# A change to a kernel

A Trainium2 kernel in raw Bass. Each change is traced through the code before it is run; then its result is given, and at the end why.

## The kernel

This version passes the check below. Parts that the changes do not touch are left out, as marked.

~~~python
from contextlib import ExitStack
import concourse.bass as bass
from concourse import mybir
ALU = mybir.AluOpType
ACT = mybir.ActivationFunctionType
AX = mybir.AxisListType
F32 = mybir.dt.float32
F16 = mybir.dt.float16
I32 = mybir.dt.int32
U32 = mybir.dt.uint32
P = 128
EPS = 1e-5
REL = 8
WA, WA_LOG2 = 16, 4
WR, WR_LOG2 = 64, 6
REGS = 32
POOL_SHARE = (2, 5)
FIELDS = 8
AHEAD = 4
FX = 1024.0
ROWS_FIRST = 8
EARLY = 3
class Mark:
    def __init__(self, sem):
        self.sem, self.n = sem, 0
    def up(self, by=1):
        self.n += by
        return self.n
def turn_table(nb, solo):
    pieces, freed, at = [], [("act", 0)] * 6, {"act": 0, "dve": 0}
    for i in range(nb):
        for j0, n in [(i, 1)] + [(j, min(8, nb - j)) for j in range(i + 1, nb, 8)]:
            k = len(pieces)
            pa, pb = 2 * k % 6, (2 * k + 1) % 6
            p = dict(i=i, j0=j0, n=n, pa=pa, pb=pb, free_a=freed[pa], free_b=freed[pb])
            p["a"] = "dve" if k + 1 > solo and (j0 == i or (k + 1) % 3 == 0) else "act"
            at[p["a"]] += 1
            freed[pa] = (p["a"], at[p["a"]])
# ... lines 39 to 46 left out
def gnn_stack(nc, io, out):
    N, D = io["x"].shape
    E = io["src"].shape[0]
    NB = -(-N // P)
    NP = NB * P
    FULL = N // P
    TAILN = N - FULL * P
    T = -(-E // P)
    TB = -(-T // P)
    TFULL = (E // P) // P
    TROWS = E // P - TFULL * P
    TREST = E - (E // P) * P
    TLAST = T - TFULL * P
    NWA = -(-N // WA)
    JA = T + NWA - 1
    JR = T + -(-N // WR) - 1
    H = io["L3_gnn_W1"].shape[2]
    HB = H // P
    CH = 512
    NCH = -(-NP // CH)
    chunk = [(c * CH, min(CH, NP - c * CH)) for c in range(NCH)]
    quads = [range(b, min(b + 4, NB)) for b in range(0, NB, 4)]
    NQ = len(quads)
    G = WR * REL // P
    GN = P // REL
    NW4 = NB * P // WR
    WPB = P // WR
    RR = REL + 1
    GB = WPB * G
    ctx = ExitStack()
    with ctx:
        def sem(name):
            return ctx.enter_context(nc.semaphore(name))
        def sb(name, shape, dt, where=None):
            return (where or ctx).enter_context(nc.sbuf_tensor(name, shape, dt))
        banks = ctx.enter_context(nc.psum_tensor("banks", [P, 8, CH], F32))
        bank = [banks[:, i, :] for i in range(8)]
        pair = [banks[:, 2 * i:2 * i + 2, :].rearrange("p a b -> p (a b)") for i in range(4)]
        ident = sb("ident", [P, P], F32)
# ... lines 86 to 100 left out
        scr_w = nc.dram_tensor("scr_windows", [1, JR], I32, kind="Internal").ap()
        scr_i = nc.dram_tensor("scr_index", [P, 2, JR], I32, kind="Internal").ap()
        scr_c = nc.dram_tensor("scr_code", [P, JR], F32, kind="Internal").ap()
        table1 = nc.dram_tensor("table1", [NP, 2 * D], F16, kind="Internal").ap()
        table2 = nc.dram_tensor("table2", [NP * REL, 2 * D], F16, kind="Internal").ap()
        ROW_NAMES = ["L0_gnn_b1", "L0_gnn_g1", "L0_gnn_beta1", "L0_gnn_b2", "L0_gnn_g2", "L0_gnn_beta2",
                     "L0_gnn_b3", "L0_gnn_g3", "L0_gnn_beta3", "L1_gnn_b", "L3_gnn_b2"]
        ROW = {name: rows[:, k, :] for k, name in enumerate(ROW_NAMES)}
        COL_NAMES = ["L2_gnn_b1", "L2_gnn_g1", "L2_gnn_beta1", "L2_gnn_b2", "L2_gnn_g2", "L2_gnn_beta2"]
        COL = {name: colp[:, k:k + 1] for k, name in enumerate(COL_NAMES)}
# ... lines 111 to 114 left out
        def carve(shape, dt=F32):
            n = 1
            for k in shape[1:]:
                n *= k
            v = flat[0:shape[0], carved[0]:carved[0] + n]
            carved[0] += n
            shape = list(shape)
            if dt == F16:
                shape[-1] *= 2
            if dt != F32:
                v = v.bitcast(dt)
            if len(shape) == 3:
                v = v.rearrange("p (a b) -> p a b", b=shape[2])
            if len(shape) == 4:
                v = v.rearrange("p (a b c) -> p a b c", b=shape[2], c=shape[3])
            assert carved[0] <= NB * NP // 2
            return v
        nlo = zT[:, 0:JA]
        code = zT[:, JA:2 * JA]
        NWORD = -(-JA // FIELDS)
        NGATE = -(-JA // 4)
# ... lines 136 to 148 left out
        S_LO, S_HI, TYPE, D_LO, D_HI, TILE = 0, 1, 2, (3, 5), (4, 6), 7
        piece = carve([P, 8, TB, P // 2], F16)
        NPICK = 5
# ... lines 152 to 162 left out
        LG = 4
        NLO, NHI, NWIN = 8, 8, 8
        AHEAD_LO, AHEAD_HI = 5, 6
        NC = NB * WA
        NG_LO = -(-JA // LG)
        own = ExitStack()
        iota = sb("iota", [P, NC], F16, own)
        minus_iota = sb("minus_iota", [P, P], F16, own)
        lo_hot = sb("lo_hot", [P, NLO, LG, P], F16, own)
        hi_hot = sb("hi_hot", [P, NHI, NC], F16, own)
        own.close()
        dense = ExitStack()
        split = sb("split", [P, NB, 2, D], F16, dense)
        hT = split[:, :, :, :].rearrange("p b s d -> p (b s d)").bitcast(F32)
        weights = sb("weights", [P, 7, D], F32, dense)
        deg = sb("deg", [P, NB], F32, dense)
        dinv = sb("dinv", [P, NB], F32, dense)
        W_NAMES = ["L0_gnn_W1", "L0_gnn_W2", "L0_gnn_W3", "L1_gnn_W", "L2_gnn_W1", "L2_gnn_W2"]
        WT = {name: weights[:, k, :] for k, name in enumerate(W_NAMES)}
        dense.close()
        rel = ExitStack()
        carved[0] = 0
        NG = 6
        NPAIR = 3
        sums = carve([P, NW4, G, D + 1])
        gath = carve([P, NG, D + 1], F16)
        hot = carve([P, NG, G * P // 2], F16)
        iota_r = carve([P, G * P // 2], F16)
        index = carve([P, 2, JR], I32)
        code_r = carve([P, JR])
        win = carve([1, JR], I32)
        place = carve([P, REL, P])
        inv = carve([P, NW4 * G])
        w1 = carve([P, RR * H])
        w2 = carve([P, HB * RR * D])
        w1_r = w1.rearrange("p (r o) -> p r o", o=H)
        w2_r = w2.rearrange("p (h r d) -> p h r d", r=RR, d=D)
        ones_all = carve([P, P])
        parts = carve([P, 2, REL * 2, D // 2], F16)
        w1p = sb("w1p", [P, 2, RR, H], F16, rel)
        w2p = w1.bitcast(F16).rearrange("p (q h r d) -> p q h r d", q=2, h=HB, r=RR)
        rowT = w2.bitcast(F16).rearrange("p (s q r n) -> p s q r n", s=2, q=2, r=RR)
        hTp = sb("hTp", [P, 2, 2, HB, P], F16, rel)
        h32 = sb("h32", [P, HB, P], F32, rel)
        bound = sb("bound", [P, 16], F32, rel)
        boundi = sb("boundi", [P, 4], I32, rel)
        scales = sb("scales", [P, 2, 4], F32, rel)
        unscale = sb("unscale", [P, 8], F32, rel)
        rel.close()
        adj_ctx.close()
        sums_g = sums[:, :, :, :].rearrange("p w g d -> p (w g) d")
        sq1, sqr = zT[:, 0:RR * H], zT[:, RR * H:RR * H + HB * D]
        sq2 = w1p.rearrange("p q r o -> p (q r o)").bitcast(F32)[:, 0:HB * REL * D]
        sqb = h32[:, 0, 0:HB]
        root_out = znode
        PRODUCTS = ((1, 0), (0, 1), (0, 0))
        W2C = REL * D
        assert W2C == 2 * CH
        x_in, param_in, prev_in, plan_out, weight_in = (
            sem(n) for n in ("x_in", "param_in", "prev_in", "plan_out", "weight_in"))
# ... lines 223 to 226 left out
        PARAMS = 16 * (len(ROW_NAMES) + len(COL_NAMES) + HB + 1)
        const_set, cleared, own_dve, own_act, own_pool = (
            sem(n) for n in ("const_set", "cleared", "own_dve", "own_act", "own_pool"))
# ... lines 230 to 242 left out
        pre_split, split_hi, split_lo, summed, z_act, projected, proj_read, normed, norm_act, norm_dve = (
            sem(n) for n in ("pre_split", "split_hi", "split_lo", "summed", "z_act", "projected", "proj_read",
                             "normed", "norm_act", "norm_dve"))
        w_turned, w_set, eps_set = (sem(n) for n in ("w_turned", "w_set", "eps_set"))
        mlp_sum, mlp_out, mlp_scale, mlp_relu, mlp_turned, x_added = (
            sem(n) for n in ("mlp_sum", "mlp_out", "mlp_scale", "mlp_relu", "mlp_turned", "x_added"))
        rel_set, place_set, ones_set, sums_zero = (sem(n) for n in ("rel_set", "place_set", "ones_set", "sums_zero"))
        hot_set, scattered, accumulated = (sem(n) for n in ("hot_set", "scattered", "accumulated"))
        squared, square_sum, bound_set, bound_root, scale_set, w_high, w_low = (
            sem(n) for n in ("squared", "square_sum", "bound_set", "bound_root", "scale_set", "w_high", "w_low"))
        row_scaled, row_turned, row_high, row_low, x_turned, x_high, x_low = (
            sem(n) for n in ("row_scaled", "row_turned", "row_high", "row_low", "x_turned", "x_high", "x_low"))
        hid_sum, hid_relu, hid_high, hid_low, tab_sum, root_sum, tab_high, tab_low, root_read, root_ready = (
            sem(n) for n in ("hid_sum", "hid_relu", "hid_high", "hid_low", "tab_sum", "root_sum", "tab_high", "tab_low",
                             "root_read", "root_ready"))
        placed, place_read = sem("placed"), sem("place_read")
        PICKS = [(0, a0, min(CH, JA - a0)) for a0 in range(0, JA, CH)]
        NADJ = len(PICKS)
        PICKS += [(1, a0, min(CH, JR - a0)) for a0 in range(0, JR, CH)]
        NREL = len(PICKS) - NADJ
        SUMS_OF = ({0: [S_LO], 1: [S_HI], 2: [D_LO[0], D_HI[0]], 3: [TILE]},
                   {0: [S_LO, S_HI], 1: [TYPE], 2: [D_LO[1], D_HI[1]], 3: [TILE]})
        def by_pool(g):
            return g * POOL_SHARE[0] % POOL_SHARE[1] < POOL_SHARE[0]
        def steps_of(g):
            return range(g * LG, min((g + 1) * LG, JA))
        pool_groups = [g for g in range(NG_LO) if by_pool(g)]
        low_at, made = {}, {True: 0, False: 0}
        for g in range(NG_LO):
            made[by_pool(g)] += len(steps_of(g))
            low_at[g] = made[by_pool(g)]
        TURNS = [turn_table(NB, 0), turn_table(NB, 18)]
        AGG = {"L0_1": 0, "L0_2": 1, "L0_3": 2, "L1": 3, "L2": 4}
        def flip(v, n):
            return v[:, 0:n * P].rearrange("p (n q) -> p n q", q=P)
        def bcast(row, n):
            return row.unsqueeze(1).broadcast_to([P, n, D])
        def percol(col):
            return col.unsqueeze(2).broadcast_to([P, col.shape[1], D])
        SQUARES = []
        SQUARES.append(("W1", bank[6], [sq1[:, c:c + H] for c in range(0, RR * H, H)]))
# ... lines 284 to 288 left out
        NB_ODD, NB_EVEN = NB // 2, NB - NB // 2
        LATE = 4 * EARLY
        LATE_ODD = NB_ODD - LATE // 2
        NORM_ACT_LAST = 2 * LATE_ODD + NB_ODD + LATE_ODD + NB_ODD
        NORM_DVE_LAST = 2 * (NB - LATE_ODD) + NB + NB_EVEN + (NB - LATE_ODD) + NB_EVEN
# ... lines 294 to 296 left out
        def _(e):
# ... lines 298 to 326 left out
            for k, name in enumerate(W_NAMES):
                e.dma_start(weights[:, k, :], io[name]).then_inc(weight_in, 16)
            e.wait_ge(summed, NCH * 5)
            e.wait_ge(plan_out, 48 * NREL)
            e.dma_start(index[:, :, :], scr_i).then_inc(list_in, 16)
            e.dma_start(code_r[:, :], scr_c).then_inc(list_in, 16)
            e.dma_start(win[:, :], scr_w).then_inc(list_in, 16)
            e.dma_start(w1_r[:, 0:REL, :], io["L3_gnn_W1"].rearrange("r k o -> k r o")).then_inc(l3_in, 16)
            e.dma_start(w1_r[:, REL, :], io["L3_gnn_root1"]).then_inc(l3_in, 16)
            for h in range(HB):
                e.dma_start(w2_r[:, h, 0:REL, :],
                            io["L3_gnn_W2"][:, h * P:h * P + P, :].rearrange("r k o -> k r o")).then_inc(l3_in, 16)
            e.dma_start(w2_r[:, :, REL, :], io["L3_gnn_root2"].rearrange("(h k) o -> k h o", k=P)).then_inc(l3_in, 16)
            for i, quad in enumerate(quads):
                q0, q1 = quad[0], quad[-1] + 1
# ... lines 342 to 344 left out
            for nb in range(NB):
                s = nb % 2
                e.wait_ge(tab_low, 2 * nb + 2)
                e.dma_start(table2[nb * P * REL:(nb + 1) * P * REL, :].rearrange("(p r) f -> p (r f)", r=REL),
                            parts[:, s, :, :].rearrange("p r d -> p (r d)")).then_inc(table2_out[s], 16)
            n_dve, n_act = 0, 0
            for i, quad in enumerate(quads):
# ... lines 352 to 366 left out
        def _(e):
# ... lines 368 to 390 left out
            for j in range(JA):
# ... lines 392 to 397 left out
                if j % LG == 0:
                    e.wait_ge(low_pool if by_pool(g) else low_dve, low_at[g])
                if j % 2 == 0:
                    e.wait_ge(high, min(j + 2, JA))
# ... lines 402 to 405 left out
            def turn(t):
                pieces, freed = TURNS[t], {"act": back_act[t], "dve": back_dve[t]}
                def count(b):
                    last = [p for p in pieces if p["i"] == b][-1]["row_done"]
                    e.wait_ge(back_act[t], last["act"])
                    if last["dve"]:
                        e.wait_ge(back_dve[t], last["dve"])
                    for h in range(NB):
                        m = e.matmul(bank[7][:, b:b + 1], adj[:, h, b * P:b * P + P], ones16[:, :],
                                     start=(h == 0), stop=(h == NB - 1))
                    if b == NB - 1:
                        m.then_inc(counted[t], 1)
                for p in pieces:
                    i, j0, n = p["i"], p["j0"], p["n"]
                    if j0 == i and i:
                        counts_due = i - 1
                    for who, value in (p["free_a"], p["free_b"]):
                        if value:
                            e.wait_ge(freed[who], value)
                    va, vb = bank[p["pa"]].bitcast(F16), bank[p["pb"]].bitcast(F16)
                    for m in range(n):
                        j = j0 + m
                        w = e.transpose(va[:, m * P:m * P + P], adj[:, i, j * P:j * P + P], ident16[:, :])
                    if j0 != i:
                        for m in range(n):
                            j = j0 + m
                            w = e.transpose(vb[:, m * P:m * P + P], adj[:, j, i * P:i * P + P], ident16[:, :])
                    w.then_inc(turned[t], 1)
                    if j0 + n == NB and i:
                        count(i - 1)
                count(NB - 1)
# ... lines 437 to 461 left out
            def project(a, i):
                W = WT[f"L0_gnn_W{a + 1}"] if a < 3 else weights[:, 6, :]
                if a == 3 and i == 0:
                    e.wait_ge(w_set, 1)
                e.wait_ge(z_act, NCH * a + i + 1)
                for b in quads[i]:
                    m = e.matmul(bank[i][:, b % 4 * P:b % 4 * P + P], zT[:, b * P:b * P + P], W, start=True, stop=True)
                m.then_inc(projected, 1)
            def first_mlp(a, c):
                c0, n = chunk[c]
                e.wait_ge(z_act, NCH * a + c + 1)
                e.matmul(bank[c][:, 0:n], WT["L2_gnn_W1"], zT[:, c0:c0 + n], start=True, stop=True).then_inc(mlp_sum, 1)
# ... lines 474 to 486 left out
            e.wait_ge(degree_read[1], 1)
            e.transpose(bank[7][:, 0:P], WT["L1_gnn_W"], ident[:, :]).then_inc(w_turned, 1)
            aggregate(3, project)
            e.wait_ge(eps_set, 1)
# ... lines 491 to 496 left out
            e.wait_ge(mlp_relu, 4)
            for b in range(NB):
                m = e.transpose(bank[b // 4 % 7][:, b % 4 * P:b % 4 * P + P], cur[:, b * P:b * P + P], ident[:, :])
                if b % 4 == 3 or b == NB - 1:
                    m.then_inc(mlp_turned, 1)
            def scatter(which):
                base = which * JR
                for j in range(JR):
                    s = j % NG
                    uses = which * (-(-(JR - s) // NG)) + j // NG + 1
                    e.wait_ge(gathered[s], 16 * uses)
                    e.wait_ge(hot_set, base + j + 1)
                    if j >= NPAIR:
                        e.wait_ge(accumulated, base + j - NPAIR + 1)
                    ps = pair[j % NPAIR]
                    for g in range(G):
                        for q, (a, b) in enumerate([(D, 2 * D + 1), (0, D)]):
                            m = e.matmul(ps[:, g * CH // 2:g * CH // 2 + b - a], hot[:, s, g * P:g * P + P],
                                         gath[:, s, a:b], start=(q == 0), stop=(q == 1), skip_group_check=True)
                    m.then_inc(scattered, 1)
                    if which == 0 and j >= REGS:
                        between(j - REGS)
            starts = [0, RR, 14, 16, 24]
            bits = {starts[i] + p: (i, p) for i, (_, _, pieces) in enumerate(SQUARES) for p in range(len(pieces))}
            def between(t):
                if t in bits:
                    i, p = bits[t]
                    _, to, pieces = SQUARES[i]
                    if t == 0:
                        e.wait_ge(squared, 4)
                        e.wait_ge(ones_set, 1)
                    if p == 0 and i >= 2:
                        e.wait_ge(bound_set, {2: 2, 3: 1, 4: 3}[i])
                    v = pieces[p]
                    e.matmul(to[:, 0:v.shape[1]], ones_all[:, :], v, start=(p == 0), stop=(p == len(pieces) - 1),
                             skip_group_check=True).then_inc(square_sum, 1)
            def turn_rows(nb):
                g0 = nb * GB
                for h in range(2):
                    e.wait_ge(row_scaled, nb + 1)
                    if nb:
                        e.wait_ge(row_low, 2 * (nb - 1) + h + 1)
                    for q in range(4):
                        m = e.transpose(bank[h][:, q * P:q * P + P], sums_g[:, g0 + 4 * h + q, 0:D], ident[:, :])
                    m.then_inc(row_turned, 1)
                if nb:
                    e.wait_ge(x_low, nb)
                e.transpose(bank[2][:, 0:P], xres[:, nb, :], ident[:, :]).then_inc(x_turned, 1)
            def hidden(nb):
                s = nb % 2
                e.wait_ge(row_low, 2 * nb + 2)
                e.wait_ge(x_low, nb + 1)
                if nb:
                    e.wait_ge(hid_relu, HB * nb)
                for o in range(HB):
                    for i, (wq, zq) in enumerate(PRODUCTS):
                        for r in range(RR):
                            m = e.matmul(bank[3][:, o * P:o * P + P], w1p[:, wq, r, o * P:o * P + P], rowT[:, s, zq, r, :],
                                         start=(i == 0 and r == 0), stop=(i == 2 and r == RR - 1), skip_group_check=True)
                m.then_inc(hid_sum, 1)
# ... lines 557 to 587 left out
            scatter(1)
            e.wait_ge(place_set, WPB * P // WR)
            for nb in range(NB):
                g0, c = nb * GB, nb % 4
# ... lines 592 to 599 left out
        def _(e):
            e.memset(ident[:, :], 0.0).then_inc(const_set, 1)
            e.wait_ge(const_set, 1)
            e.affine_select(out=ident[:, :], in_=ident[:, :], compare_op=ALU.not_equal, fill=1.0, base=0,
                            pattern=[[-1, P]], channel_multiplier=1).then_inc(const_set, 1)
            e.wait_ge(const_set, 2)
            e.tensor_copy(ident16[:, :], ident[:, :]).then_inc(const_set, 1)
            e.memset(ones_row[:, :], 1.0).then_inc(const_set, 1)
            e.memset(ones16[:, :], 1.0).then_inc(const_set, 1)
# ... lines 609 to 614 left out
            e.iota(iota[:, :], pattern=[[1, NC]], base=0, channel_multiplier=0,
                   allow_small_or_imprecise_dtypes=True).then_inc(iotas_set, 1)
            e.iota(minus_iota[:, :], pattern=[[-1, P]], base=0, channel_multiplier=0,
                   allow_small_or_imprecise_dtypes=True).then_inc(iotas_set, 1)
            e.wait_ge(iotas_set, 2)
            e.wait_ge(planned, NADJ)
            for g in pool_groups:
                if g >= NLO:
                    e.wait_ge(crossed, (g - NLO + 1) * LG)
                for j in steps_of(g):
                    k = j % LG
                    e.tensor_scalar(lo_hot[:, g % NLO, k, :], minus_iota[:, :], nlo[:, j:j + 1], None,
                                    ALU.is_equal).then_inc(low_pool, 1)
            e.wait_ge(x_top, 1)
            e.partition_all_reduce(small[:, 7:8], small[:, 6:7], P, bass.bass_isa.ReduceOp.max).then_inc(x_max, 1)
            e.wait_ge(summed, NCH * 5)
            e.memset(gath[:, :, :], 1.0).then_inc(rel_set, 1)
            e.iota(iota_r[:, :], pattern=[[1, G * P]], base=0, channel_multiplier=0,
                   allow_small_or_imprecise_dtypes=True).then_inc(rel_set, 1)
            e.memset(place[:, :, :], 0.0).then_inc(own_pool, 1)
            e.wait_ge(own_pool, 1)
            for a in range(0, P, WR):
                for w in range(WPB):
                    e.tensor_copy(place[a:a + WR, w * G:(w + 1) * G, w * WR:(w + 1) * WR],
                                  ident[a:a + WR, a:a + WR].unsqueeze(1).broadcast_to([WR, G, WR])).then_inc(place_set, 1)
                    e.wait_ge(place_set, a // WR * WPB + w + 1)
            e.memset(ones_all[:, :], 1.0).then_inc(ones_set, 1)
            e.memset(sums[:, :, :, :], 0.0).then_inc(sums_zero, 1)
            def gather(which, table):
                base = which * JR
                for j in range(JR):
                    s = j % NG
                    if base + j >= NG:
                        e.wait_ge(scattered, base + j - NG + 1 if j >= NG else base)
                    e.indirect_dma_start(
                        gath[:, s, 0:2 * D], None, table,
                        bass.IndirectOffsetOnAxis(ap=index[:, which, j:j + 1].bitcast(U32), axis=0)).then_inc(gathered[s], 16)
            e.wait_ge(list_in, 48)
            e.wait_ge(rel_set, 2)
            e.wait_ge(table1_out, 16 * NQ)
            gather(0, table1)
            for nb in range(NB):
                e.wait_ge(row_turned, 2 * nb + 2)
                e.memset(sums_g[:, nb * GB:(nb + 1) * GB, :], 0.0).then_inc(sums_zero, 1)
            for s in range(2):
                e.wait_ge(table2_out[s], 16 * ((NB - s + 1) // 2))
            gather(1, table2)
        @block.scalar
        def _(e):
            for k, name in enumerate(ROW_NAMES):
                e.dma_start(rows[:, k, :],
                            io[name].rearrange("(a d) -> a d", a=1).broadcast_to([P, D])).then_inc(param_in, 16)
            for k, name in enumerate(COL_NAMES):
                e.dma_start(colp[:, k:k + 1], io[name].rearrange("(d a) -> d a", a=1)).then_inc(param_in, 16)
            for h in range(HB):
                e.dma_start(colp[:, 8 + h:9 + h],
                            io["L3_gnn_b1"][h * P:h * P + P].rearrange("(d a) -> d a", a=1)).then_inc(param_in, 16)
            e.dma_start(colp[:, 10:11],
                        io["L2_gnn_eps"].rearrange("(a d) -> a d", a=1).broadcast_to([P, 1])).then_inc(param_in, 16)
            dst2 = io["dst"][0:(E // P) * P].rearrange("(t e) -> t e", e=P)[:, P - 1:P]
            e.wait_ge(cleared, 4)
# ... lines 676 to 713 left out
            def turn(t):
                for k, p in enumerate(TURNS[t]):
                    i, j0, n = p["i"], p["j0"], p["n"]
                    if "act" in (p["a"], p["b"]):
                        e.wait_ge(turned[t], k + 1)
                    if p["a"] == "act":
                        e.activation(adj[:, j0:j0 + n, i * P:i * P + P], flip(bank[p["pa"]].bitcast(F16), n),
                                     ACT.Copy).then_inc(back_act[t], 1)
                    if p["b"] == "act":
                        e.activation(adj[:, i, j0 * P:(j0 + n) * P], bank[p["pb"]].bitcast(F16)[:, 0:n * P],
                                     ACT.Copy).then_inc(back_act[t], 1)
            def sqrt(n):
                e.wait_ge(var_set, roots.n + 1)
                e.activation(root[:, 1, 0:n], root[:, 0, 0:n], ACT.Sqrt).then_inc(root_set, 1)
                roots.up()
            def split_high(src, quad, scale):
                q0, q1 = quad[0], quad[-1] + 1
                e.activation(split[:, q0:q1, 0, :], src[:, q0:q1, :],
                             ACT.Copy if isinstance(scale, float) else ACT.Identity, scale=scale).then_inc(split_hi, 1)
                splits.up()
            def z_rows(a, chunks, unscale_):
                func = ACT.Copy if isinstance(unscale_, float) else ACT.Identity
                for c in chunks:
                    c0, n = chunk[c]
                    e.wait_ge(summed, NCH * a + c + 1)
                    e.activation(zT[:, c0:c0 + n], bank[c][:, 0:n], func, scale=unscale_).then_inc(z_act, 1)
            def normalize(dst, src, quad):
                for b in quad:
                    if b % 2:
                        e.activation(dst[:, b, :], src[:, b, :], ACT.Identity, bias=nmr[:, b:b + 1],
                                     scale=rstd[:, b:b + 1]).then_inc(norm_act, 1)
                        normals.up()
# ... lines 746 to 824 left out
            e.activation(sqb, colp[:, 8:8 + HB], ACT.Square).then_inc(squared, 1)
            e.activation(sqr.rearrange("p (h d) -> p h d", d=D), w2_r[:, :, REL, :], ACT.Square).then_inc(squared, 1)
            e.activation(sq2.rearrange("p (h c) -> p h c", h=HB), w2_r[:, :, 0:REL, :].rearrange("p h r d -> p h (r d)"),
                         ACT.Square).then_inc(squared, 1)
            e.wait_ge(bound_set, 6)
            e.activation(bound[:, 12:16], bound[:, 8:12], ACT.Sqrt).then_inc(bound_root, 1)
            e.wait_ge(scale_set, 1)
# ... lines 832 to 836 left out
            def turn_rows(nb):
                s = nb % 2
                for h in range(2):
                    v = bank[h][:, :].rearrange("p (r n) -> p r n", n=WR)
                    hi = rowT[:, s, 0, 0:REL, h * WR:(h + 1) * WR]
                    e.wait_ge(row_turned, 2 * nb + h + 1)
                    if h == 0 and nb >= 2:
                        e.wait_ge(hid_sum, nb - 1)
                    e.activation(hi, v, ACT.Copy).then_inc(row_high, 1)
                e.wait_ge(x_turned, nb + 1)
                e.activation(rowT[:, s, 0, REL, :], bank[2][:, 0:P], ACT.Copy, scale=FX).then_inc(x_high, 1)
            def hidden(nb):
                s = nb % 2
                e.wait_ge(hid_sum, nb + 1)
                if nb:
                    e.wait_ge(hid_low, nb)
                for o in range(HB):
                    e.activation(h32[:, o, :], bank[3][:, o * P:o * P + P], ACT.Relu, bias=unscale[:, 4 + o:5 + o],
                                 scale=unscale[:, 0:1]).then_inc(hid_relu, 1)
                e.wait_ge(hid_relu, HB * (nb + 1))
                if nb >= 2:
                    e.wait_ge(root_sum, nb - 1)
                e.activation(hTp[:, s, 0, :, :], h32[:, :, :], ACT.Copy).then_inc(hid_high, 1)
            def table_rows(nb):
                s = nb % 2
                for y in range(2):
                    rows2 = parts[:, s, 8 * y:8 * y + 8, :].rearrange("p (r q) d -> p r q d", q=2)
                    e.wait_ge(tab_sum, 2 * nb + y + 1)
                    if nb >= 2 and y == 0:
                        e.wait_ge(table2_out[s], 16 * (nb // 2))
                    e.activation(rows2[:, :, 0, :], bank[4 + y].rearrange("p (r d) -> p r d", d=D), ACT.Identity,
                                 scale=unscale[:, 2:3]).then_inc(tab_high, 1)
# ... lines 869 to 882 left out
        def _(e):
# ... lines 884 to 901 left out
            def low_high(v, lo, hi):
                e.wait_ge(own_dve, own.n)
                e.tensor_scalar(v_i[:, 1, :, :], v, P - 1, None, ALU.bitwise_and).then_inc(own_dve, 1)
                a = own.up()
                e.wait_ge(own_dve, a)
                e.tensor_copy(piece[:, lo, :, :], v_i[:, 1, :, :]).then_inc(own_dve, 1)
                own.up()
                e.tensor_tensor(piece[:, hi, :, :], v, v_i[:, 1, :, :], ALU.subtract).then_inc(own_dve, 1)
                own.up()
# ... lines 911 to 946 left out
            def expand(c):
                k, a0, n = PICKS[c]
                W = (WA, WR)[k]
                sets = bank[4 * (c % 2):4 * (c % 2) + 4]
                st = steps[:, a0:a0 + n]
                PLACE, GE, IN, WIN, X, Y = (exp_f[:, i, 0:n] for i in range(6))
# ... lines 953 to 1036 left out
            def high_hot(j):
                if j < JA:
                    if j >= NHI:
                        e.wait_ge(crossed, j - NHI + 1)
                    e.tensor_scalar(hi_hot[:, j % NHI, :], iota[:, :], code[:, j:j + 1], None,
                                    ALU.is_equal).then_inc(high, 1)
            def low_hots(g):
                if g < NG_LO and not by_pool(g):
                    if g >= NLO:
                        e.wait_ge(crossed, (g - NLO + 1) * LG)
                    for j in steps_of(g):
                        e.tensor_scalar(lo_hot[:, g % NLO, j % LG, :], minus_iota[:, :], nlo[:, j:j + 1], None,
                                        ALU.is_equal).then_inc(low_dve, 1)
# ... lines 1050 to 1065 left out
            def turn(t):
                for k, p in enumerate(TURNS[t]):
                    i, j0, n = p["i"], p["j0"], p["n"]
                    if "dve" in (p["a"], p["b"]):
                        e.wait_ge(turned[t], k + 1)
                    if p["a"] == "dve":
                        e.tensor_copy(adj[:, j0:j0 + n, i * P:i * P + P],
                                      flip(bank[p["pa"]].bitcast(F16), n)).then_inc(back_dve[t], 1)
                    if p["b"] == "dve":
                        e.tensor_copy(adj[:, i, j0 * P:(j0 + n) * P],
                                      bank[p["pb"]].bitcast(F16)[:, 0:n * P]).then_inc(back_dve[t], 1)
            def take_degrees(t):
                e.wait_ge(counted[t], 1)
                e.tensor_copy(deg[:, :], bank[7][:, 0:NB]).then_inc(degree_read[t], 1)
                e.wait_ge(degree_read[t], 1)
# ... lines 1081 to 1095 left out
            def stats_of(src, quad, at):
                for b in quad:
                    e.wait_ge(own_dve, at[b])
                    e.bn_stats(stats[:, b, :], src[:, b, :]).then_inc(own_dve, 1)
                    own.up()
                e.wait_ge(own_dve, own.n)
                for b in quad:
                    e.bn_aggr(mv[:, b, :], stats[:, b, :]).then_inc(own_dve, 1)
                    own.up()
            def norm_params(b0=0, b1=NB):
                e.wait_ge(own_dve, own.n)
                rsqrt(rstd[:, b0:b1], mv[:, b0:b1, 1], EPS)
                e.scalar_tensor_tensor(out=nmr[:, b0:b1], in0=mv[:, b0:b1, 0], scalar=-1.0, in1=rstd[:, b0:b1],
                                       op0=ALU.mult, op1=ALU.mult).then_inc(normed, 1)
                e.wait_ge(normed, norms.up())
            def normalize(dst, src, quad, both=True):
                for b in quad:
                    if b % 2 and both:
                        normal_acts.up()
                    else:
                        e.tensor_scalar(dst[:, b, :], src[:, b, :], rstd[:, b:b + 1], nmr[:, b:b + 1], ALU.mult,
                                        ALU.add).then_inc(norm_dve, 1)
                        normals.up()
            def split_low(src, quad, scale):
                q0, q1 = quad[0], quad[-1] + 1
                e.wait_ge(split_hi, highs.up())
                e.scalar_tensor_tensor(out=split[:, q0:q1, 1, :], in0=src[:, q0:q1, :], scalar=scale,
                                       in1=split[:, q0:q1, 0, :], op0=ALU.mult, op1=ALU.subtract).then_inc(split_lo, 1)
                lows.up()
            def power_scale(k, top):
                e.wait_ge(own_dve, own.n)
                e.tensor_scalar(small[:, k:k + 1], top, 2.0 ** -100, 2.0 ** 110, ALU.max, ALU.min).then_inc(own_dve, 1)
                e.wait_ge(own_dve, own.up())
                e.tensor_scalar(smalli[:, 0:1], small[:, k:k + 1].bitcast(I32), 0x7F800000, None,
                                ALU.bitwise_and).then_inc(own_dve, 1)
                e.wait_ge(own_dve, own.up())
                e.tensor_scalar(small[:, k + 1:k + 2], smalli[:, 0:1].bitcast(F32), 2.0 ** -14, None,
                                ALU.mult).then_inc(own_dve, 1)
                e.wait_ge(own_dve, own.up())
                e.reciprocal(small[:, k:k + 1], small[:, k + 1:k + 2]).then_inc(own_dve, 1)
                own.up()
# ... lines 1137 to 1208 left out
                if layer < 3:
                    for i in range(EARLY):
                        split_low(znode, quads[i], scale)
                for i in range(NQ - 2, NQ):
                    stats_of(znode, quads[i], ats[i - NQ + 2])
                norm_params(LATE, NB)
                for i in range(EARLY, NQ):
                    relu_rows(layer, i)
                    if layer < 3:
                        split_low(znode, quads[i], scale)
            turn(1)
            take_degrees(1)
            e.wait_ge(w_turned, 1)
            e.tensor_copy(weights[:, 6, :], bank[7][:, 0:P]).then_inc(w_set, 1)
            norm_params()
            for quad in quads:
                normalize(xres, znode, quad)
                e.wait_ge(norm_act, normal_acts.n)
                e.wait_ge(norm_dve, normals.n)
                split_low(xres, quad, FX)
            def with_bias(i):
                at, quad = {}, quads[i]
                e.wait_ge(projected, projections.up())
                for b in quad:
                    e.scalar_tensor_tensor(out=znode[:, b, :], in0=ROW["L1_gnn_b"], scalar=deg[:, b:b + 1],
                                           in1=bank[i][:, b % 4 * P:b % 4 * P + P], op0=ALU.mult,
                                           op1=ALU.add).then_inc(own_dve, 1)
                    e.wait_ge(own_dve, own.up())
                    v = e.tensor_tensor(znode[:, b, :], znode[:, b, :], xres[:, b, :], ALU.add)
                    if b == quad[-1]:
                        v.then_inc(proj_read, 1)
                        e.wait_ge(proj_read, reads.up())
                    else:
                        v.then_inc(own_dve, 1)
                        own.up()
                    at[b] = own.n
                return at
            for i in range(EARLY):
                stats_of(znode, quads[i], with_bias(i))
# ... lines 1248 to 1252 left out
            ats = [with_bias(i) for i in range(NQ - 2, NQ)]
            e.tensor_scalar(weights[:, 6, :], ident[:, :], colp[:, 10:11], FX, ALU.mult, ALU.mult).then_inc(eps_set, 1)
            e.wait_ge(norm_dve, normals.n)
            for i in range(EARLY):
# ... lines 1257 to 1287 left out
                                bank[i % 7][:, 0:n * P].rearrange("p (b d) -> p b d", d=P), ALU.add).then_inc(own_dve, 1)
                own.up()
            a = own.n
            for quad in quads:
                stats_of(xres, quad, {b: a for b in quad})
            norm_params()
            for quad in quads:
                normalize(xres, xres, quad)
                e.wait_ge(norm_act, normal_acts.n)
                e.wait_ge(norm_dve, normals.n)
                split_low(xres, quad, FX)
            def one_hot(which, j):
                s, base = j % NG, which * JR
                if base + j >= NG:
                    e.wait_ge(scattered, base + j - NG + 1 if j >= NG else base)
                e.tensor_scalar(hot[:, s, :], iota_r[:, :], code_r[:, j:j + 1], None, ALU.is_equal).then_inc(hot_set, 1)
            def relation_sums(which, factor):
                base = which * JR
                for j in range(AHEAD):
                    one_hot(which, j)
                for j in range(JR):
                    ps = pair[j % NPAIR]
                    if j % REGS == 0:
                        n = min(REGS, JR - j)
                        e.load(regs[0:n], win[0:1, j:j + n])
                    e.wait_ge(scattered, base + j + 1)
                    if j:
                        e.wait_ge(accumulated, base + j)
                    c = e.snap(regs[j % REGS], min_val=0, max_val=NW4 - 1)
                    a = sums[:, bass.ds(c, 1), :, :].rearrange("p o g d -> p (o g) d")
                    e.tensor_tensor(a, a, ps[:, :].rearrange("p (g d) -> p g d", g=G)[:, :, 0:D + 1],
                                    ALU.add).then_inc(accumulated, 1)
                    if j + AHEAD < JR:
                        one_hot(which, j + AHEAD)
                    if which == 0 and j >= REGS:
                        between(j - REGS)
                cnt = sums[:, :, :, D].rearrange("p w g -> p (w g)")
                e.wait_ge(accumulated, base + JR)
                e.tensor_scalar(inv[:, :], cnt, 1.0, None, ALU.max).then_inc(own_dve, 1)
                e.wait_ge(own_dve, own.up())
                e.reciprocal(inv[:, :], inv[:, :]).then_inc(own_dve, 1)
                e.wait_ge(own_dve, own.up())
                e.tensor_scalar(inv[:, :], inv[:, :], factor, None, ALU.mult).then_inc(own_dve, 1)
                e.wait_ge(own_dve, own.up())
            SUMMED = {}
# ... lines 1333 to 1336 left out
            def between(t):
                if t == 10:
                    e.wait_ge(square_sum, SUMMED["W1"])
                    e.tensor_reduce(bound[:, 8:9], bank[6][:, 0:H], AX.X, ALU.add).then_inc(bound_set, 1)
                elif t == 12:
                    e.wait_ge(square_sum, SUMMED["B1"])
                    e.tensor_reduce(bound[:, 1:2], bank[7][:, 0:HB], AX.X, ALU.add).then_inc(bound_set, 1)
                elif t == 13:
                    e.wait_ge(bound_set, 2)
                    e.scalar_tensor_tensor(out=bound[:, 2:3], in0=bound[:, 8:9], scalar=float(RR * D), in1=bound[:, 1:2],
                                           op0=ALU.mult, op1=ALU.add).then_inc(own_dve, 1)
# ... lines 1348 to 1353 left out
                elif t in (19, 21):
                    q = (t - 19) // 2
                    e.tensor_reduce(bound[:, 5 + q:6 + q], bank[7 - q][:, :], AX.X, ALU.add).then_inc(bound_set, 1)
                elif t == 26:
                    e.wait_ge(square_sum, SUMMED["R2"])
                    e.tensor_reduce(bound[:, 7:8], bank[7][:, 0:HB * D], AX.X, ALU.add).then_inc(bound_set, 1)
                elif t == 27:
                    e.wait_ge(bound_set, 5)
                    e.tensor_reduce(bound[:, 10:11], bound[:, 5:8], AX.X, ALU.add).then_inc(own_dve, 1)
                    own.up()
# ... lines 1364 to 1371 left out
                elif t == 30:
                    e.wait_ge(own_dve, own.n)
                    e.tensor_tensor(bound[:, 11:12], bound[:, 9:10], bound[:, 0:1], ALU.mult).then_inc(bound_set, 1)
                elif t == 32:
                    e.wait_ge(bound_root, 1)
# ... lines 1377 to 1420 left out
            def scale_rows(nb):
                g0 = nb * GB
                e.tensor_tensor(sums_g[:, g0:g0 + GB, 0:D], sums_g[:, g0:g0 + GB, 0:D],
                                inv[:, g0:g0 + GB].unsqueeze(2).broadcast_to([P, GB, D]), ALU.mult).then_inc(row_scaled, 1)
            e.wait_ge(sums_zero, 1)
            e.wait_ge(list_in, 48)
            e.wait_ge(rel_set, 2)
            relation_sums(0, 1.0)
            def turn_rows(nb):
                s = nb % 2
                for h in range(2):
                    v = bank[h][:, :].rearrange("p (r n) -> p r n", n=WR)
                    hi, lo = (rowT[:, s, q, 0:REL, h * WR:(h + 1) * WR] for q in range(2))
                    e.wait_ge(row_high, 2 * nb + h + 1)
                    e.tensor_tensor(lo, v, hi, ALU.subtract).then_inc(row_low, 1)
                e.wait_ge(x_high, nb + 1)
                e.scalar_tensor_tensor(out=rowT[:, s, 1, REL, :], in0=bank[2][:, 0:P], scalar=FX, in1=rowT[:, s, 0, REL, :],
                                       op0=ALU.mult, op1=ALU.subtract).then_inc(x_low, 1)
            def hidden(nb):
                s = nb % 2
                e.wait_ge(hid_high, nb + 1)
                e.tensor_tensor(hTp[:, s, 1, :, :], h32[:, :, :], hTp[:, s, 0, :, :], ALU.subtract).then_inc(hid_low, 1)
            def table_rows(nb):
                s = nb % 2
                for y in range(2):
                    rows2 = parts[:, s, 8 * y:8 * y + 8, :].rearrange("p (r q) d -> p r q d", q=2)
                    e.wait_ge(tab_high, 2 * nb + y + 1)
                    e.scalar_tensor_tensor(out=rows2[:, :, 1, :], in0=bank[4 + y].rearrange("p (r d) -> p r d", d=D),
                                           scalar=unscale[:, 2:3], in1=rows2[:, :, 0, :], op0=ALU.mult,
                                           op1=ALU.subtract).then_inc(tab_low, 1)
                e.wait_ge(root_sum, nb + 1)
                e.scalar_tensor_tensor(out=root_out[:, nb, :], in0=bank[6][:, 0:P], scalar=unscale[:, 1:2],
                                       in1=ROW["L3_gnn_b2"], op0=ALU.mult, op1=ALU.add).then_inc(root_read, 1)
# ... lines 1454 to 1487 left out
_INS = ['x', 'src', 'dst', 'edge_type_8'] + [f"L0_gnn_{p}{i}" for i in (1, 2, 3) for p in ("W", "b", "g", "beta")] + \
# ... lines 1489 to 1491 left out
def kernel(**inputs):
# ... lines 1493 to 1498 left out
    for name in _INS:
        a = _np.ascontiguousarray(inputs[name])
        arrays[f"in_{name}_dram"] = a
        io[name] = nc.dram_tensor(f"in_{name}_dram", a.shape, _mybir.dt.from_np(a.dtype), kind="ExternalInput").ap()
    x = arrays["in_x_dram"]
    out = nc.dram_tensor("out_0_dram", x.shape, _mybir.dt.from_np(x.dtype), kind="ExternalOutput").ap()
# ... lines 1505 to 1508 left out
~~~

## The check

Each version is built for the chip and then run in the instruction-level simulator with its race detector on. The run must end, and the outputs must be finite and agree with the reference within bounds. A version can fail by a data race, a semaphore race, a deadlock, NaN or inf, wrong values, a read of memory that it has not written, or a refusal by the build. The simulator fills memory that was never written with NaN and refuses most reads of bytes that still belong to an earlier tile.

## Change 1, to the kernel above

~~~diff
--- before.py
+++ after.py
@@ -16,7 +16,7 @@
 REGS = 32
 POOL_SHARE = (2, 5)
 FIELDS = 8
-AHEAD = 4
+AHEAD = 6
 FX = 1024.0
 ROWS_FIRST = 8
 EARLY = 3
@@ -182,27 +182,27 @@
         dense.close()
         rel = ExitStack()
         carved[0] = 0
-        NG = 6
-        NPAIR = 3
+        NG, NH = 12, 8
+        PAIR_FROM = 128
         sums = carve([P, NW4, G, D + 1])
         gath = carve([P, NG, D + 1], F16)
-        hot = carve([P, NG, G * P // 2], F16)
+        hot = carve([P, NH, G * P // 2], F16)
         iota_r = carve([P, G * P // 2], F16)
         index = carve([P, 2, JR], I32)
         code_r = carve([P, JR])
         win = carve([1, JR], I32)
-        place = carve([P, REL, P])
         inv = carve([P, NW4 * G])
         w1 = carve([P, RR * H])
         w2 = carve([P, HB * RR * D])
         w1_r = w1.rearrange("p (r o) -> p r o", o=H)
         w2_r = w2.rearrange("p (h r d) -> p h r d", r=RR, d=D)
+        parts = carve([P, 2, REL * 2, D // 2], F16)
         ones_all = carve([P, P])
-        parts = carve([P, 2, REL * 2, D // 2], F16)
         w1p = sb("w1p", [P, 2, RR, H], F16, rel)
         w2p = w1.bitcast(F16).rearrange("p (q h r d) -> p q h r d", q=2, h=HB, r=RR)
         rowT = w2.bitcast(F16).rearrange("p (s q r n) -> p s q r n", s=2, q=2, r=RR)
         hTp = sb("hTp", [P, 2, 2, HB, P], F16, rel)
+        place = sb("place", [P, REL, P], F32, rel)
         h32 = sb("h32", [P, HB, P], F32, rel)
         bound = sb("bound", [P, 16], F32, rel)
         boundi = sb("boundi", [P, 4], I32, rel)
@@ -262,6 +262,11 @@
         NREL = len(PICKS) - NADJ
         SUMS_OF = ({0: [S_LO], 1: [S_HI], 2: [D_LO[0], D_HI[0]], 3: [TILE]},
                    {0: [S_LO, S_HI], 1: [TYPE], 2: [D_LO[1], D_HI[1]], 3: [TILE]})
+        def pair_of(which, j):
+            if which == 0 and j < PAIR_FROM:
+                return j % 3, j - 3
+            j0 = 0 if which else PAIR_FROM
+            return (j - j0) % 4, j - 4 if which or j >= PAIR_FROM + 4 else PAIR_FROM - 1
         def by_pool(g):
             return g * POOL_SHARE[0] % POOL_SHARE[1] < POOL_SHARE[0]
         def steps_of(g):
@@ -506,12 +511,15 @@
                     uses = which * (-(-(JR - s) // NG)) + j // NG + 1
                     e.wait_ge(gathered[s], 16 * uses)
                     e.wait_ge(hot_set, base + j + 1)
-                    if j >= NPAIR:
-                        e.wait_ge(accumulated, base + j - NPAIR + 1)
-                    ps = pair[j % NPAIR]
+                    k, emptied = pair_of(which, j)
+                    if which == 0 and j == PAIR_FROM:
+                        e.wait_ge(bound_set, 6)
+                    if emptied >= 0:
+                        e.wait_ge(accumulated, base + emptied + 1)
+                    ps = pair[k]
                     for g in range(G):
                         for q, (a, b) in enumerate([(D, 2 * D + 1), (0, D)]):
-                            m = e.matmul(ps[:, g * CH // 2:g * CH // 2 + b - a], hot[:, s, g * P:g * P + P],
+                            m = e.matmul(ps[:, g * CH // 2:g * CH // 2 + b - a], hot[:, j % NH, g * P:g * P + P],
                                          gath[:, s, a:b], start=(q == 0), stop=(q == 1), skip_group_check=True)
                     m.then_inc(scattered, 1)
                     if which == 0 and j >= REGS:
@@ -631,13 +639,6 @@
             e.memset(gath[:, :, :], 1.0).then_inc(rel_set, 1)
             e.iota(iota_r[:, :], pattern=[[1, G * P]], base=0, channel_multiplier=0,
                    allow_small_or_imprecise_dtypes=True).then_inc(rel_set, 1)
-            e.memset(place[:, :, :], 0.0).then_inc(own_pool, 1)
-            e.wait_ge(own_pool, 1)
-            for a in range(0, P, WR):
-                for w in range(WPB):
-                    e.tensor_copy(place[a:a + WR, w * G:(w + 1) * G, w * WR:(w + 1) * WR],
-                                  ident[a:a + WR, a:a + WR].unsqueeze(1).broadcast_to([WR, G, WR])).then_inc(place_set, 1)
-                    e.wait_ge(place_set, a // WR * WPB + w + 1)
             e.memset(ones_all[:, :], 1.0).then_inc(ones_set, 1)
             e.memset(sums[:, :, :, :], 0.0).then_inc(sums_zero, 1)
             def gather(which, table):
@@ -656,6 +657,13 @@
             for nb in range(NB):
                 e.wait_ge(row_turned, 2 * nb + 2)
                 e.memset(sums_g[:, nb * GB:(nb + 1) * GB, :], 0.0).then_inc(sums_zero, 1)
+            e.memset(place[:, :, :], 0.0).then_inc(own_pool, 1)
+            e.wait_ge(own_pool, 1)
+            for a in range(0, P, WR):
+                for w in range(WPB):
+                    e.tensor_copy(place[a:a + WR, w * G:(w + 1) * G, w * WR:(w + 1) * WR],
+                                  ident[a:a + WR, a:a + WR].unsqueeze(1).broadcast_to([WR, G, WR])).then_inc(place_set, 1)
+                    e.wait_ge(place_set, a // WR * WPB + w + 1)
             for s in range(2):
                 e.wait_ge(table2_out[s], 16 * ((NB - s + 1) // 2))
             gather(1, table2)
@@ -1218,14 +1226,14 @@
                         split_low(znode, quads[i], scale)
             turn(1)
             take_degrees(1)
-            e.wait_ge(w_turned, 1)
-            e.tensor_copy(weights[:, 6, :], bank[7][:, 0:P]).then_inc(w_set, 1)
             norm_params()
             for quad in quads:
                 normalize(xres, znode, quad)
                 e.wait_ge(norm_act, normal_acts.n)
                 e.wait_ge(norm_dve, normals.n)
                 split_low(xres, quad, FX)
+            e.wait_ge(w_turned, 1)
+            e.tensor_copy(weights[:, 6, :], bank[7][:, 0:P]).then_inc(w_set, 1)
             def with_bias(i):
                 at, quad = {}, quads[i]
                 e.wait_ge(projected, projections.up())
@@ -1297,16 +1305,16 @@
                 e.wait_ge(norm_dve, normals.n)
                 split_low(xres, quad, FX)
             def one_hot(which, j):
-                s, base = j % NG, which * JR
-                if base + j >= NG:
-                    e.wait_ge(scattered, base + j - NG + 1 if j >= NG else base)
+                s, base = j % NH, which * JR
+                if base + j >= NH:
+                    e.wait_ge(scattered, base + j - NH + 1 if j >= NH else base)
                 e.tensor_scalar(hot[:, s, :], iota_r[:, :], code_r[:, j:j + 1], None, ALU.is_equal).then_inc(hot_set, 1)
             def relation_sums(which, factor):
                 base = which * JR
                 for j in range(AHEAD):
                     one_hot(which, j)
                 for j in range(JR):
-                    ps = pair[j % NPAIR]
+                    ps = pair[pair_of(which, j)[0]]
                     if j % REGS == 0:
                         n = min(REGS, JR - j)
                         e.load(regs[0:n], win[0:1, j:j + n])
~~~

### Trace

1. The hunks, in order.
- `AHEAD` 4→6: lead of the DVE `one_hot` over the adds; `hot_set`, `scattered`.
- `NG, NH = 12, 8`, `PAIR_FROM = 128`: `gath` has 12 slots, `hot` 8. `place` leaves the carve and becomes an `sb` tensor in `rel`. `parts` and `ones_all` swap.
- `pair_of`: the PSUM pair and the step whose add frees it; brings in `pair[3]` (banks 6, 7).
- PE `scatter`: waits on `accumulated` and `bound_set`; reads `hot[:, j % NH]`.
- Pool: the `place` block (`own_pool`, `place_set`) moves behind `gather(0)` and the `sums_g` memsets.
- DVE: the `w_turned` wait and the copy bank 7 → `weights[:, 6, :]` (`w_set`) move behind the `split_low` loop.
- DVE `one_hot` and `relation_sums`: `NH` and `pair_of`.

2. Carve space. `W2C == 2 * CH` gives D = 128; G = 4, WPB = 2; `colp` columns 8..9 for b1 with eps at 10 point to HB = 2, H = 256. In words, `gath` goes 774→1548, `hot` 1536→2048, and `place` frees 1024: net +262. The old total is 1040·NB + 10374 + 4·JR against 64·NB². NB = 23 gives 34294 > 33856, so the passing code has NB ≥ 24. At NB = 24 the new total is 35596 + 4·JR ≤ 36864, which holds for JR ≤ 317. E is not printed, so the assert cannot be evaluated; it could newly trip only for JR in 318..382.

3. `rel` space and aliasing, taking NB = 24 and scopes that start at one address. Bytes: `w1p` 0..9216, `hTp` ..11264, `place` ..15360, `h32` ..16384, small tensors to about 16528. `dense` ends at 12288 + 3584 + 192 = 16064. Growth is 464 bytes; the full total cannot be formed. Does `place` overwrite live data? It covers the tail of `split` and `weights` 0..5. Pool has passed `e.wait_ge(table1_out, 16 * NQ)` and `e.wait_ge(row_turned, 2 * nb + 2)` for nb = NB−1 before the memset. The Trainium skill, page "PSUM — Partial Sum Buffer", states that matmuls start and complete in program order, so every PE read of the weights is over by then.

4. `h32` now lies over `weights[:, 6, :]`, `deg` and `dinv`. Its first write is `sqb` on ACT; the waits directly before it are left out. The neighbouring square reads `w2_r`, which SP loads only after `e.wait_ge(summed, NCH * 5)`. The full `h32` write waits `hid_sum`, far behind the L2 matmuls. The printed lines show no clash.

5. The moved `place` block. Memset, `own_pool` ≥ 1, then four copies, each followed by a wait for `place_set` 1, 2, 3, 4; its waits travel with it. PE reads `place` after `e.wait_ge(place_set, WPB * P // WR)` = 4, behind `scatter(1)`. The block depends on nothing from PE beyond `row_turned`, so `gather(1)` still follows. Operands are SBUF only, legal on Pool.

6. `gath` ring, NG = 12. Round 0: j = 0..11 issue without a wait; j = 12 waits `scattered` ≥ 1, the last reader of slot 0; j = 100, slot 4, waits 89, which is step 88, slot 4. Round 1: j < 12 waits `scattered` ≥ JR. PE waits `gathered[s]` ≥ 16·uses, with the round-0 count ⌈(JR − s)/12⌉, and one DMA is in flight per slot. The creation of `gathered` is left out. The memset `gath[:, :, :]` writes the ones column of all 12 slots.

7. `hot` ring, NH = 8, AHEAD = 6. The prologue writes slots 0..5. After add j, `one_hot(j + 6)` waits `scattered` ≥ base + j − 1. For j = 2: one_hot(8), slot 0, waits 1, which is step 0. For j = 50: one_hot(56), slot 0, waits 49, which is step 48, slot 0. DVE already passed `scattered` ≥ base + j + 1, so it never blocks here. Round 1, j < 8, waits JR, covering every round-0 read. PE reads slot `j % NH` after `hot_set` ≥ base + j + 1; writer and reader agree on the slot.

8. `pair_of`, round 0. For j < 128: (j % 3, j − 3), wait `accumulated` ≥ j − 2, the old value. j = 127 uses pair 1. j = 128..131 use pairs 0..3 with emptied = 127 and wait ≥ 128, all earlier adds. Can that block for ever? Add 127 needs `scattered` ≥ 128, given by step 127, so no. j = 132: pair 0, emptied 128, wait 129, which is the add that read pair 0. DVE takes the same `pair_of(which, j)[0]`.

9. Banks 6 and 7 in round 0: do the square sums still use them at j = 131? The DVE reads of them that raise `bound_set` are at t = 10, 12, 19, 21, 26, giving `bound_set` 1..5; t = 27 waits 5; t = 30 (j = 62) gives 6. PE executes `e.wait_ge(bound_set, 6)` at j = 128, which closes the reuse. PE's own square matmuls start no later than t = 24 plus a few pieces, well before. After the round, `row_scaled` follows `e.wait_ge(accumulated, base + JR)`, which frees all four pairs for `turn_rows` and what follows on PE.

10. Round 1: (j % 4, j − 4); j = 0..3 carry no `accumulated` wait, j = 4 waits JR + 1. Banks 0..5 are covered by `gathered` ← `table2_out` ← `tab_low` = 2·NB. New is j = 3 writing bank 6, whose last reader is the DVE `root_out` instruction (`root_read`), issued after that `tab_low`. What orders it? The printed wait at j = 3 is `hot_set` ≥ JR + 4, raised by DVE instructions issued later than that read on a strict-FIFO queue. Any wait on `root_read` or `root_ready` between the last `table_rows` and `relation_sums(1)`, or before `scatter(1)`, lies in left-out lines (557–587, 1454–1487). The printed lines do not prove a race.

11. The moved `w_set` copy. PE transposes into bank 7 after `degree_read[1]`, and `project` reads `weights[:, 6, :]` only after `e.wait_ge(w_set, 1)`. Is there a cycle? Between `take_degrees(1)` and the copy the printed DVE waits are on ACT and DVE semaphores, and `w_turned` is raised before `aggregate(3, project)` starts. Is bank 7 rewritten before the later copy? `z_rows` and `project` index `bank[c]` and `bank[i]`, 0..5 at NB = 24; the body of `aggregate` is left out. The later eps write to the same slot follows `projected`, hence `w_set`.

12. Weighing. No fault is certain on the printed lines. In order of meeting, the possible ones are a build refusal for space (steps 2 and 3, small growth, totals not formable) and a race on bank 6 at round 1, j = 3 (step 10). The riskiest access that can be fully checked is the first write to `pair[3]` at j = 131 of round 0, closed by `e.wait_ge(bound_set, 6)`. Both rings and the pair rotation count out correctly. The forecast is a pass, with the bank 6 reuse as the main remaining risk.

Verdict before the run: it passes the check (chance of passing: 66 in 100).

### Result

The version passed the check. It also gave the right result on a Trainium2 chip.

## Why change 1 passed

A near version failed with a data race:

~~~text
RaceCondition: Single-core race (core 0)
WRITE(place) without proper synchronization with prior op READ(weights) which is PE instruction #5520, but this WRITE is only synchronized with PE instructions through #5519.
Prior Instruction I-19164 :  PE Matmult wait:S[z_act]>=34 out=[dt.float32@banks_set+2560:[[4096, 128], [1, 512]]] in=[dt.float32@zT_set+2560:[[3200, 128], [1, 512]], dt.float32@weights_set+512:[[896, 128], [1, 128]]] start_tensor_calc=True stop_tensor_calc=True tile_size=(128, 128) tile_position=(0, 0)  update:S[mlp_sum]++1
Current Instruction I-40560 :  PL Memset out=[dt.float32@place_set:[[1024, 128], [1, 1024]]] mode=Const constant=0  update:S[own_pool]++1
~~~

From that version to this one:

~~~diff
--- before.py
+++ after.py
@@ -198,4 +198,5 @@
         w2_r = w2.rearrange("p (h r d) -> p h r d", r=RR, d=D)
         parts = carve([P, 2, REL * 2, D // 2], F16)
+        ones_all = carve([P, P])
         w1p = sb("w1p", [P, 2, RR, H], F16, rel)
         w2p = w1.bitcast(F16).rearrange("p (q h r d) -> p q h r d", q=2, h=HB, r=RR)
@@ -203,5 +204,4 @@
         hTp = sb("hTp", [P, 2, 2, HB, P], F16, rel)
         place = sb("place", [P, REL, P], F32, rel)
-        ones_all = sb("ones_all", [P, P], F32, rel)
         h32 = sb("h32", [P, HB, P], F32, rel)
         bound = sb("bound", [P, 16], F32, rel)
@@ -640,11 +640,4 @@
             e.iota(iota_r[:, :], pattern=[[1, G * P]], base=0, channel_multiplier=0,
                    allow_small_or_imprecise_dtypes=True).then_inc(rel_set, 1)
-            e.memset(place[:, :, :], 0.0).then_inc(own_pool, 1)
-            e.wait_ge(own_pool, 1)
-            for a in range(0, P, WR):
-                for w in range(WPB):
-                    e.tensor_copy(place[a:a + WR, w * G:(w + 1) * G, w * WR:(w + 1) * WR],
-                                  ident[a:a + WR, a:a + WR].unsqueeze(1).broadcast_to([WR, G, WR])).then_inc(place_set, 1)
-                    e.wait_ge(place_set, a // WR * WPB + w + 1)
             e.memset(ones_all[:, :], 1.0).then_inc(ones_set, 1)
             e.memset(sums[:, :, :, :], 0.0).then_inc(sums_zero, 1)
@@ -665,4 +658,11 @@
                 e.wait_ge(row_turned, 2 * nb + 2)
                 e.memset(sums_g[:, nb * GB:(nb + 1) * GB, :], 0.0).then_inc(sums_zero, 1)
+            e.memset(place[:, :, :], 0.0).then_inc(own_pool, 1)
+            e.wait_ge(own_pool, 1)
+            for a in range(0, P, WR):
+                for w in range(WPB):
+                    e.tensor_copy(place[a:a + WR, w * G:(w + 1) * G, w * WR:(w + 1) * WR],
+                                  ident[a:a + WR, a:a + WR].unsqueeze(1).broadcast_to([WR, G, WR])).then_inc(place_set, 1)
+                    e.wait_ge(place_set, a // WR * WPB + w + 1)
             for s in range(2):
                 e.wait_ge(table2_out[s], 16 * ((NB - s + 1) // 2))
~~~

The weak place is `place`, which the change turns from a `carve` view into `sb("place", [P, REL, P], F32, rel)`, on bytes that `dense` used.

The message gives a `zT` row of 3200 and `z_act>=34` = 7·4 + 5 + 1, so NCH = 7 and likely NB = 25. With both scopes starting at one address, `place` spans bytes 11264..15360 and `weights` starts at 12800. Slot 4, `WT["L2_gnn_W1"]` (`weights_set+512`), lies at 14848..15360, inside `place`.

In the near version the Pool memset I-40560 stood behind `e.wait_ge(summed, NCH * 5)`, which ordered it through PE instruction #5519. The `first_mlp` matmul I-19164 (#5520) reads that slot and comes later, so nothing ordered the two. In the original kernel the memset stood at the same place, but `place` was carved from `flat` and did not overlay `weights`.

In the passing version the block follows `e.wait_ge(row_turned, 2 * nb + 2)`, whose increments come from PE transposes issued after all L2 matmuls. The other differing lines move `ones_all` from `rel` back into the carve. By the same count it lay at 15360..15872, over slot 5 of `weights`, but the message does not name it.

The rule, from the message: a write to reused bytes that another engine read needs a wait that covers their last reader. The Trainium skill, page "PSUM — Partial Sum Buffer", states that matmuls complete in program order, so the later PE increment covers I-19164. The chip run gave the right result; no chip run of the near version is shown.

The trace in hindsight. Step 3 decided it: it found the overlay and closed it with `row_turned`. Steps 2, 3, 4 and 11 rested on the guess NB = 24; the message points to 25.
- Step 2, "only for JR in 318..382": 842..906, as 36636 + 4·JR ≤ 40000.
- Step 3, "`weights` 0..5": 0..4. "Growth is 464 bytes": `dense` ends at about 16600, above about 16528, so no growth.
- Step 4, "`weights[:, 6, :]`, `deg` and `dinv`": slots 5 and 6.
- Step 11, "0..5": 0..6, still not bank 7.

Steps 4, 6, 10 and 11 rested on left-out lines. The pass settles space and, for the checker, bank 6 in round 1.

To carry over. When a buffer moves into an SBUF scope that reuses the bytes of a closed one, add up the offsets to see which old tensors it overlays, and check that a wait before its first write covers the last reader of each. A wait that was enough at the old address may stop short of that reader.
